# A change to a kernel

A Trainium2 kernel in raw Bass. Each change is traced through the code before it is run; then its result is given, and at the end why.

## The inputs

From the reference program:

~~~python
kernel_name = 'mk_seq_preln_d1_jaxref_r4_f8d974'
~~~

The reference program's inputs, by name, type and shape:

~~~text
L0_attn_x: float32 [4, 1024, 256]
L0_attn_ln_g: float32 [256]
L0_attn_ln_b: float32 [256]
L0_attn_Wq: float32 [256, 1024]
L0_attn_Wk: float32 [256, 1024]
L0_attn_Wv: float32 [256, 1024]
L0_attn_Wo: float32 [1024, 256]
L0_ffn_w1: float32 [1024, 256]
L0_ffn_b1: float32 [1024]
L0_ffn_w2: float32 [256, 1024]
L0_ffn_b2: float32 [256]
~~~

## The kernel

This version passes the check below. Parts that the changes do not touch are left out, as marked.

~~~python
from contextlib import ExitStack
import concourse.bass as bass
from concourse import mybir
P = 128
ALU = mybir.AluOpType
ACT = mybir.ActivationFunctionType
F32 = mybir.dt.float32
F16 = mybir.dt.float16
BATCH, SEQ, DM = 4, 1024, 256
HEADS, HD, RANK = 16, 64, 8
CHUNK = P
CPB = SEQ // CHUNK
PAIRS_B = CPB // 2
NCH = BATCH * CPB
PAIRS = HEADS // 2
KT = DM // P
HALF = HD // 2
FF = 1024
FT = FF // P
BANK = 512
RIDGE, LN_EPS, SCALE, DECAY = 1e-4, 1e-5, 0.125, 0.9
GROUP = 4
LAG = PAIRS_B + 1
ALL_PAIRS = NCH // 2
CUTS = (1, LAG, LAG + 1, LAG + 2, ALL_PAIRS)
SWEEPS = [(0, 0), (0, 1), (1, 0), (0, 2), (1, 1), (0, 3), (1, 2), (1, 3)]
PROGRAM = [("project", 0), ("load", 0), ("sweep", 0, HALF), ("project", 1), ("load", 1), ("schur", 0), ("load", 2),
           ("sweep", 1, HALF), ("project", 2), ("load", 3), ("sweep", 2, HALF), ("schur", 1), ("sweep", 3, 8), ("load", 4),
           ("joint", 0, 2, 3, 6), ("joint", 2, 4, 4, 8), ("load", 5), ("schur", 2), ("load", 6), ("sweep", 5, 12),
           ("fused", 4, 5, 5, 4, 0), ("fused", 5, 6, 5, 6, None), ("fused", 6, 7, 6, 8, None), ("schur", 3),
           ("sweep", 6, 12), ("load", 7), ("fused", 7, 8, 6, 2, None), ("fused", 8, 9, 7, 4, 1),
           ("fused", 9, 11, 7, 6, None),
           ("fused", 11, 12, None, 0, None), ("fused", 12, 13, None, 0, 2), ("fused", 13, 16, None, 0, None),
           ("fused", 16, 17, None, 0, 3), ("fused", 17, 21, None, 0, None)]
PRODUCT_STEPS = (1, 2, 4, 5, 7, 8)
BESIDE = ALL_PAIRS - PAIRS_B
NZ_BANK, WR_BANK, OT_BANKS = (6, 0), (6, 1), ((7, 6), (3, 4))
SLOTS = {0: (0, 0, 0, 0), 2: (1, 1, 0, 0), 4: (1, 1, 2, 0), 5: (1, 1, 2, 1), 6: (1, 1, 3, 1), 8: (1, 2, 3, 2)}
def merged(program):
    stages = []
    for stage, *at in program:
        if stage in ("load", "sweep"):
            continue
        if stage in ("joint", "fused"):
            if stages and stages[-1][0] == stage:
                stages[-1] = (stage, stages[-1][1], at[1])
            else:
                stages.append((stage, at[0], at[1]))
        else:
            stages.append((stage, *at))
    return stages
def build(nc, x, ln_g, ln_b, Wq, Wk, Wv, Wo, w1, b1, w2, b2, out):
    x_rows = x.rearrange("b s d -> (b s) d")
    x_groups = x_rows.rearrange("(g k p) d -> g p k d", p=P, k=GROUP)
    out_chunks = out.rearrange("b s d -> (b s) d").rearrange("(c p) d -> c p d", p=P)
    def scratch(name, shape):
        return nc.dram_tensor(name, shape, F32, kind="Internal").ap()
    xhat_d = scratch("xhat_d", [NCH, P, DM])
    res_d = scratch("res_d", [NCH, P, DM])
    gc_d = scratch("gc_d", [NCH, PAIRS, 2 * HD, 2 * HD])
    q_d = scratch("q_d", [NCH, P, PAIRS, P])
    schur_d = scratch("schur_d", [NCH, P, P])
    inv_d = [scratch(f"inv{k}_d", [NCH, PAIRS, 2, HALF, HALF]) for k in range(2)]
    z_d = scratch("z_d", [NCH, P, 2 * HD])
    yt_d = scratch("yt_d", [NCH, P, 2 * P])
    m_d = scratch("m_d", [2 * NCH, PAIRS, RANK, RANK])
    minv_d = scratch("minv_d", [2 * NCH, PAIRS, RANK, RANK])
    with ExitStack() as ctx:
        def sb(name, shape, dt=F32):
            return ctx.enter_context(nc.sbuf_tensor(name, shape, dt))
        def sem(name):
            return ctx.enter_context(nc.semaphore(name))
        bank = [ctx.enter_context(nc.psum_tensor(f"bank{n}", [P, BANK], F32)) for n in range(8)]
        wqkv = sb("wqkv", [P, 3, KT, HEADS * HD])
        wo = sb("wo", [P, PAIRS, DM])
        s1t = sb("s1t", [P, KT, FF], F16)
        s2t = sb("s2t", [P, FT, DM], F16)
        ident = sb("ident", [P, P])
        ident16 = sb("ident16", [P, P], F16)
        ones = sb("ones", [P, P])
        diag = sb("diag", [P, KT, P])
        gain = sb("gain", [P, KT])
        bias = sb("bias", [P, KT])
        b1c = sb("b1c", [P, FT])
        b2r = sb("b2r", [P, DM])
        alpha1 = sb("alpha1", [P, FT])
        alpha2 = sb("alpha2", [P, KT])
        alpha2r = sb("alpha2r", [P, DM])
        half_neg = sb("half_neg", [P, GROUP])
        work = sb("work", [P, 4, HALF * HALF])
        w1n = work[:, 0:2, :].rearrange("p a n -> p (a n)").rearrange("p (t d) -> p t d", d=DM)
        w2n = work[:, 2:4, :]
        early = sb("early", [P, 3 * 2 * GROUP * DM])
        xg, lng, hatg = (early[:, 2 * GROUP * DM * n:2 * GROUP * DM * (n + 1)].rearrange(
            "p (a k d) -> p a k d", a=2, k=GROUP) for n in range(3))
        stats = sb("stats", [P, GROUP, 6])
        mv = sb("mv", [P, GROUP, 2])
        mv2 = sb("mv2", [P, GROUP, 2])
        veps = sb("veps", [P, GROUP])
        veps2 = sb("veps2", [P, GROUP])
        rstd = sb("rstd", [P, GROUP])
        rstd2 = sb("rstd2", [P, GROUP])
        xh = sb("xh", [P, 2, DM])
# ... lines 104 to 120 left out
        def late(*dims):
            size = 1
            for n in dims:
                size *= n
            part = early[:, used[0]:used[0] + size]
            used[0] += size
            assert used[0] <= early.shape[1]
            return part.rearrange("p (a b) -> p a b", a=dims[0]) if len(dims) == 2 else part
# ... lines 129 to 170 left out
        ln_step = sem("ln_step")
        veps_ready = sem("veps_ready")
        rstd_ready = sem("rstd_ready")
        hat_ready = sem("hat_ready")
        ln_stored = [sem(f"ln_stored{g}") for g in range(NCH // GROUP)]
        xhat_loaded = [sem(f"xhat_loaded{n}") for n in range(2)]
        xnt_ready = sem("xnt_ready")
        xnt_copied = sem("xnt_copied")
        kvq_ready = sem("kvq_ready")
        kvq_copied = sem("kvq_copied")
        gc_ready = sem("gc_ready")
        gc_copied = sem("gc_copied")
        gc_stored = [sem(f"gc_stored{n}") for n in range(2)]
        q_stored = [sem(f"q_stored{n}") for n in range(2)]
        blocks_loaded = [sem(f"blocks_loaded{n}") for n in range(2)]
        t_ready = sem("t_ready")
        t_copied = sem("t_copied")
        eye_placed = sem("eye_placed")
        turned_ready, turned_copied = sem("turned_ready"), sem("turned_copied")
        schur_ready = sem("schur_ready")
        schur_copied = sem("schur_copied")
        schur_stored = [sem(f"schur_stored{n}") for n in range(2)]
        sweep_loaded = [sem(f"sweep_loaded{n}") for n in range(2)]
        swept = sem("swept")
        inverted = sem("inverted")
        mirrored = sem("mirrored")
        inv_stored = [sem(f"inv_stored{k}") for k in range(len(SWEEPS))]
        solve_loaded = [sem(f"solve_loaded{n}") for n in range(2)]
        y_ready, y_copied = sem("y_ready"), sem("y_copied")
        g1_ready, r1_done = sem("g1_ready"), sem("r1_done")
        w2_ready, w2_copied = sem("w2_ready"), sem("w2_copied")
        g2_ready, r2_done = sem("g2_ready"), sem("r2_done")
        w_ready, w_copied = sem("w_ready"), sem("w_copied")
        wbd_copied = sem("wbd_copied")
        wbdt_ready, wbdt_copied = sem("wbdt_ready"), sem("wbdt_copied")
        y2_ready, y2_copied = sem("y2_ready"), sem("y2_copied")
        z_ready, z_copied = sem("z_ready"), sem("z_copied")
        m_ready, m_copied = sem("m_ready"), sem("m_copied")
        yt_ready, yt_copied = sem("yt_ready"), sem("yt_copied")
        factors_stored = [sem(f"factors_stored{n}") for n in range(2)]
        m_loaded = sem("m_loaded")
        m_inverted = sem("m_inverted")
        minv_stored = [sem(f"minv_stored{n}") for n in range(BATCH)]
        apply_loaded = [sem(f"apply_loaded{n}") for n in range(2)]
        nz_ready, nz_copied = sem("nz_ready"), sem("nz_copied")
        wr_ready = sem("wr_ready")
        state_cleared = sem("state_cleared")
        state_done = sem("state_done")
        ot_ready, ot_copied = sem("ot_ready"), sem("ot_copied")
        wo_ready = sem("wo_ready")
        x2_done = sem("x2_done")
        x2b_done = sem("x2b_done")
        ln3_step = sem("ln3_step")
        ve3_ready, rs3_ready, x3_ready = sem("ve3_ready"), sem("rs3_ready"), sem("x3_ready")
        y3t_ready, y3t_copied = sem("y3t_ready"), sem("y3t_copied")
        h_ready, h_copied = sem("h_ready"), sem("h_copied")
        high_done, low_done = sem("high_done"), sem("low_done")
        ident16_done = sem("ident16_done")
        o_ready, scaled, o_done = sem("o_ready"), sem("scaled"), sem("o_done")
        out_stored = [sem(f"out_stored{n}") for n in range(2)]
        block = ctx.enter_context(nc.Block())
        def wait(eng, s, value):
            if isinstance(value, int) and value <= 0:
                return
            eng.wait_ge(s, value)
        def each_pair(eng, first, last, body):
            if first == 0:
                for par in range(2):
                    body(0, par)
                first = 1
            with eng.Fori(first, last) as i:
                for par in range(2):
                    body(i, par)
        def each_two_pairs(eng, b, body):
            first = PAIRS_B // 2 * b
            if first == 0:
                for v in range(2):
                    body(v, v)
                first = 1
            with eng.Fori(first, PAIRS_B // 2 * (b + 1)) as g:
                for v in range(2):
                    body(2 * g + v, v)
        def schur_columns(v):
            return slice(HALF * (1 + v), HALF * (2 + v))
        def fused_pairs(eng, lo, hi, chunk):
            while lo < hi:
                stop = min([cut for cut in CUTS if cut > lo] + [hi])
                stop = min(stop, hi)
                has_a, has_b, has_e = lo < ALL_PAIRS, lo >= LAG, lo > LAG
                def pair(i):
                    for par in range(2):
                        chunk((i, par) if has_a else None, (i - LAG, par) if has_b else None,
                              ((i - LAG, 0) if has_b and par else (i - LAG - 1, 1) if has_e else None))
                if stop - lo == 1:
                    pair(lo)
                else:
                    with eng.Fori(lo, stop) as i:
                        pair(i)
                lo = stop
        LAST = (ALL_PAIRS - 1, 1)
        @block.sync
        def _(sp):
            sp.dma_start(gain[:], ln_g.rearrange("(t p) -> p t", p=P), allow_slow_non_contiguous=True).then_inc(consts_loaded, 16)
            sp.dma_start(bias[:], ln_b.rearrange("(t p) -> p t", p=P), allow_slow_non_contiguous=True).then_inc(consts_loaded, 16)
            sp.dma_start(b1c[:], b1.rearrange("(t p) -> p t", p=P), allow_slow_non_contiguous=True).then_inc(consts_loaded, 16)
            sp.dma_start(w1n, w1.rearrange("(t p) d -> p t d", p=P)).then_inc(ffw_loaded, 16)
            sp.dma_start(w2n, w2.rearrange("(t p) h -> p t h", p=P)).then_inc(ffw_loaded, 16)
            for n, w in enumerate((Wk, Wv, Wq)):
                sp.dma_start(wqkv[:, n], w.rearrange("(t p) h -> p t h", p=P)).then_inc(qkv_loaded, 16)
            sp.dma_start(wo[:], Wo.rearrange("(h p) d -> p h d", p=P)).then_inc(qkv_loaded, 16)
            sp.dma_start(b2r[:], b2.rearrange("(a d) -> a d", a=1).broadcast_to([P, DM])).then_inc(b2_loaded, 16)
            def store_gc(i, par):
                wait(sp, gc_copied, 2 * (2 * i + par + 1))
                sp.dma_start(gc_d[bass.ds(2 * i + par, 1)].rearrange("c h r n -> (c r) h n"), gc[:, par]
                             ).then_inc(gc_stored[par], 16)
            def store_q(i, par):
                wait(sp, kvq_copied, 6 * (2 * i + par + 1))
                sp.dma_start(q_d[bass.ds(2 * i + par, 1)].rearrange("a p h r -> (a p) h r"),
                             qt[:, par]).then_inc(q_stored[par], 16)
            def project(i, par, lead):
                c = 2 * i + par
                wait(sp, xnt_ready, c - 1)
                sp.dma_start(xh[:, par], xhat_d[bass.ds(c, 1)].rearrange("a p d -> (a p) d")).then_inc(xhat_loaded[par], 16)
                if not lead or par == 1:
                    if not lead:
                        store_gc(i - 1, par)
                    store_q(i if par else i - 1, 1 - par)
            def blocks(i, par, which, s):
                dst = (pbd, sbd)[which]
                for a in range(2):
                    lo = HD * a + HALF * which
                    sp.dma_start(dst[lo:lo + HALF, par, :, lo:lo + HALF],
                                 inv_d[which][bass.ds(2 * i + par, 1), :, a].rearrange("c h i j -> (c i) h j")
                                 ).then_inc(s, 16)
            def load_gram(i, par, s):
                src = gc_d[bass.ds(2 * i + par, 1)].rearrange("c h r n -> (c r) h n")
                sp.dma_start(gct[:, par], src).then_inc(s, 16)
                for a in range(2):
                    sl = slice(HD * a, HD * (a + 1))
                    sp.dma_start(gbd[sl, par, :, sl], src[sl, :, 0:HD]).then_inc(s, 16)
            def store_schur(i, par):
                wait(sp, schur_copied, 2 * i + par + 1)
                sp.dma_start(schur_d[bass.ds(2 * i + par, 1)].rearrange("c p n -> (c p) n"), sch[:, par]
                             ).then_inc(schur_stored[par], 16)
            def load_schur(i, v):
                for par in range(2):
                    c = 2 * i + par
                    wait(sp, t_ready, c - 1)
                    wait(sp, schur_ready, c - 3)
                    sp.dma_start(gct[:, par, :, schur_columns(v)], gc_d[bass.ds(c, 1), :, :, HALF:HD].rearrange(
                        "c h r n -> (c r) h n")).then_inc(blocks_loaded[par], 16)
                    blocks(i, par, 0, blocks_loaded[par])
            def solve(i, par):
                c = 2 * i + par
                wait(sp, w_ready, c - 1)
                wait(sp, r2_done, c - 1)
                load_gram(i, par, solve_loaded[par])
                blocks(i, par, 0, solve_loaded[par])
                blocks(i, par, 1, solve_loaded[par])
            def store_factors(i, par):
                c = 2 * i + par
                wait(sp, yt_copied, c + 1)
                sp.dma_start(yt_d[bass.ds(c, 1)].rearrange("a r n -> (a r) n"), yts[:, par]).then_inc(factors_stored[par], 16)
                wait(sp, z_copied, c + 1)
                sp.dma_start(z_d[bass.ds(c, 1)].rearrange("a r n -> (a r) n"), zs[:, par]).then_inc(factors_stored[par], 16)
                wait(sp, m_copied, c + 1)
                for a in range(2):
                    sl = slice(RANK * a, RANK * (a + 1))
                    sp.dma_start(m_d[bass.ds(2 * c + a, 1)].rearrange("a h r n -> (a r) h n"),
                                 ms[sl, par].rearrange("r (h n) -> r h n", h=PAIRS)[:, :, sl]).then_inc(factors_stored[par], 16)
# ... lines 341 to 357 left out
            def store_out(i, par):
                c = 2 * i + par
                wait(sp, o_done, c + 1)
                sp.dma_start(out_chunks[bass.ds(c, 1)].rearrange("a p d -> (a p) d"), yo[:, par]).then_inc(out_stored[par], 16)
            def project_all(b):
                first, last = PAIRS_B * b, PAIRS_B * (b + 1)
                sp.wait_ge(ln_stored[2 * b], 32)
                for par in range(2):
                    project(first, par, True)
                for par in range(2):
                    project(first + 1, par, False)
                sp.wait_ge(ln_stored[2 * b + 1], 32)
                with sp.Fori(first + 2, last) as i:
                    for par in range(2):
                        project(i, par, False)
                store_gc(last - 1, 0)
                store_q(last - 1, 1)
                store_gc(last - 1, 1)
            def schur_all(b, solved):
                first, last = PAIRS_B * b, PAIRS_B * (b + 1)
                for n in range(2):
                    sp.wait_ge(gc_stored[n], 16 * last)
                sp.wait_ge(inv_stored[SWEEPS.index((0, b))], 16)
                wait(sp, w_ready, solved)
                wait(sp, r2_done, solved)
                load_schur(first, 0)
                for i in range(first + 1, last):
                    load_schur(i, i % 2)
                    for par in range(2):
                        store_schur(i - 1, par)
                for par in range(2):
                    store_schur(last - 1, par)
            def solve_inputs(n):
                if n % PAIRS_B == 0 and n < ALL_PAIRS:
                    for k in range(2):
                        sp.wait_ge(inv_stored[SWEEPS.index((k, n // PAIRS_B))], 64 if k else 16)
            def apply_inputs(n):
                if n >= LAG and (n - LAG) % PAIRS_B == 0:
                    sp.wait_ge(minv_stored[(n - LAG) // PAIRS_B], 16)
                    if n == LAG:
                        for m in range(2):
                            sp.wait_ge(q_stored[m], 16 * NCH // 2)
            def fused(lo, hi, projected, formed):
                sp.wait_ge(schur_ready, formed)
                for n in range(2):
                    sp.wait_ge(gc_stored[n], 8 * projected)
                def loads(i, par, has_a, has_b):
                    if has_a:
                        solve(i, par)
                    if has_b:
                        load_apply(i - LAG, par)
                def stores(i, par, has_a, has_e):
                    if has_a:
                        store_factors(i, par)
                    if has_e:
                        store_out(*((i - LAG, 0) if par else (i - LAG - 1, 1)))
                n = lo
                while n < hi:
                    solve_inputs(n)
                    apply_inputs(n)
                    cuts = [c for c in range(n + 1, hi) if c in CUTS or c % PAIRS_B == 0 or (c - LAG) % PAIRS_B == 0
                            or c == ALL_PAIRS + 1 or c == lo + 1]
                    stop = min(cuts + [hi])
                    has_a, has_b = n < ALL_PAIRS, n >= LAG
                    def pair(i):
                        loads(i, 0, has_a, has_b)
                        if n > lo:
                            stores(i - 1, 1, n <= ALL_PAIRS, n - 1 >= LAG)
                        loads(i, 1, has_a, has_b)
                        stores(i, 0, has_a, n > LAG)
                    if stop - n == 1:
                        pair(n)
                    else:
                        with sp.Fori(n, stop) as i:
                            pair(i)
                    n = stop
                stores(hi - 1, 1, hi - 1 < ALL_PAIRS, hi - 1 >= LAG)
            def joint(lo, hi, projected, formed):
                sp.wait_ge(schur_ready, formed)
                for g in range(2):
                    sp.wait_ge(ln_stored[2 * (BATCH - 1) + g], 32)
                solve_inputs(lo)
                def loads(i, par):
                    solve(i, par)
                    c = 2 * (i + BESIDE) + par
                    wait(sp, xnt_ready, c - 1)
                    sp.dma_start(xh[:, par], xhat_d[bass.ds(c, 1)].rearrange("a p d -> (a p) d")).then_inc(xhat_loaded[par], 16)
                def stores(i, par, lead):
                    if not lead:
                        store_gc(*((i + BESIDE, 0) if par else (i + BESIDE - 1, 1)))
                    store_factors(i, par)
                    store_q(i + BESIDE, par)
# ... lines 450 to 455 left out
                stores(lo + 1, 0, False)
                with sp.Fori(lo + 2, hi) as i:
                    loads(i, 0)
                    stores(i - 1, 1, False)
                    loads(i, 1)
                    stores(i, 0, False)
                stores(hi - 1, 1, False)
                store_gc(hi + BESIDE - 1, 1)
            sp.wait_ge(zeroed, 12)
            projected = formed = solved = 0
            for stage, *at in merged(PROGRAM):
# ... lines 467 to 472 left out
                elif stage == "joint":
                    joint(*at, projected, formed)
                    projected += CPB
                    solved = 2 * at[1]
                elif stage == "fused":
                    fused(*at, projected, formed)
                    solved = 2 * min(at[1], ALL_PAIRS)
            store_out(*LAST)
# ... lines 481 to 484 left out
        def _(pool):
# ... lines 486 to 495 left out
            for g in range(NCH // GROUP):
# ... lines 497 to 504 left out
                if g + 2 < NCH // GROUP:
                    pool.dma_start(xg[:, g % 2], x_groups[g + 2]).then_inc(x_loaded[g % 2], 16)
            def load(k):
                which, b = SWEEPS[k]
                chunks = slice(CPB * b, CPB * (b + 1))
# ... lines 510 to 513 left out
                dst = work[:, 2 * (k % 2), :].rearrange("p (i j) -> p i j", i=HALF)
                if which == 0:
                    src = gc_d[chunks, :, :, 0:HALF].rearrange("c h (s r) n -> (c h s) r n", s=2)[:, 0:HALF]
                    pool.dma_start(dst, src).then_inc(sweep_loaded[k % 2], 16)
                else:
                    for g in range(4):
                        pool.dma_start(dst[HALF * g:HALF * (g + 1)],
                                       schur_d[chunks].rearrange("c (a i) n -> (c a) i n", i=HALF)
                                       [:, :, HALF * g:HALF * (g + 1)]).then_inc(sweep_loaded[k % 2], 16)
            def finish(k):
                which, b = SWEEPS[k]
                pool.wait_ge(inverted, k + 1)
                if k >= 1:
                    pool.wait_ge(inv_stored[k - 1], 64 if SWEEPS[k - 1][0] else 16)
                src = work[:, 2 * (k % 2), :].rearrange("p (i j) -> p i j", i=HALF)
                nc.gpsimd.affine_select(out=upper[:], in_=src, compare_op=ALU.is_ge, fill=0.0, base=0,
                                        pattern=[[-1, HALF], [1, HALF]], channel_multiplier=0).then_inc(mirrored, 1)
                nc.gpsimd.affine_select(out=lower[:], in_=src.rearrange("p i j -> p j i"), compare_op=ALU.is_gt,
                                        fill=0.0, base=0, pattern=[[1, HALF], [-1, HALF]],
                                        channel_multiplier=0).then_inc(mirrored, 1)
                pool.wait_ge(mirrored, 3 * k + 2)
                nc.gpsimd.tensor_tensor(upper[:], upper[:], lower[:], ALU.add).then_inc(mirrored, 1)
                pool.wait_ge(mirrored, 3 * k + 3)
                if which == 0:
                    pool.dma_start(inv_d[0][CPB * b:CPB * (b + 1)].rearrange("c h s i j -> (c h s) (i j)"),
                                   upper[:].rearrange("p i j -> p (i j)")).then_inc(inv_stored[k], 16)
                else:
                    for g in range(4):
                        pool.dma_start(inv_d[1][CPB * b:CPB * (b + 1), 2 * g:2 * g + 2].rearrange(
                            "c u s i j -> c (u s) (i j)"), upper[HALF * g:HALF * (g + 1)].rearrange("p i j -> p (i j)")
                                       ).then_inc(inv_stored[k], 16)
            pool.wait_ge(sgn_copied, 8)
            def norm3(i, par):
                c = 2 * i + par
                wait(pool, ve3_ready, c + 1)
                nc.gpsimd.tensor_tensor(rs3[:], ve3[:], half_neg[:, 0:1], ALU.pow).then_inc(rs3_ready, 1)
            def small_load(b):
                for n in range(2):
                    pool.wait_ge(factors_stored[n], 64 * PAIRS_B * (b + 1))
                if b:
                    pool.wait_ge(minv_stored[b - 1], 16)
                pool.dma_start(msw[:, 0], m_d[2 * CPB * b:2 * CPB * (b + 1)].rearrange("c h i j -> (c h) i j")
                               ).then_inc(m_loaded, 16)
            def small_finish(b):
                pool.wait_ge(m_inverted, b + 1)
                pool.dma_start(minv_d[2 * CPB * b:2 * CPB * (b + 1)].rearrange("c h i j -> (c h) (i j)"),
                               msw[:, 0].rearrange("p i j -> p (i j)")).then_inc(minv_stored[b], 16)
            swept_so_far = [0] * len(SWEEPS)
            def advance(k, pivots):
                swept_so_far[k] += pivots
                if swept_so_far[k] == HALF:
                    finish(k)
            def norm(a, b, e):
                if b:
                    norm3(*b)
            for stage, *at in PROGRAM:
                if stage == "load":
                    load(*at)
                elif stage == "sweep":
                    advance(*at)
                elif stage == "joint":
                    lo, hi, k, pivots = at
                    advance(k, 2 * (hi - lo) * pivots)
                elif stage == "fused":
                    lo, hi, k, pivots, small = at
                    if small is None:
                        if lo >= LAG:
                            fused_pairs(pool, lo, hi, norm)
                    else:
                        small_load(small)
                        if lo >= LAG:
                            norm3(lo - LAG, 0)
                        small_finish(small)
                        if lo >= LAG:
                            norm3(lo - LAG, 1)
                    if k is not None:
                        advance(k, 2 * (hi - lo) * pivots)
        @block.scalar
        def _(act):
            act.wait_ge(ffw_loaded, 32)
            for t in range(FT):
                if t:
                    act.wait_ge(abs_done, t)
                nc.scalar.activation(absw[:, 0:DM], w1n[:, t], ACT.Abs, accum_out=alpha1[:, t:t + 1]).then_inc(abs_done, 1)
            for t in range(KT):
                act.wait_ge(abs_done, FT + t)
                nc.scalar.activation(absw, w2n[:, t], ACT.Abs, accum_out=alpha2[:, t:t + 1]).then_inc(abs_done, 1)
            act.wait_ge(abs_done, FT + KT)
            nc.scalar.activation(w1n, w1n, ACT.Sign).then_inc(sign_done, 1)
            nc.scalar.activation(w2n, w2n, ACT.Sign).then_inc(sign_done, 1)
            nc.scalar.mul(alpha1[:], alpha1[:], 1.0 / DM).then_inc(alpha_done, 1)
            nc.scalar.mul(alpha2[:], alpha2[:], 1.0 / FF).then_inc(alpha_done, 1)
            act.wait_ge(alpha_done, 2)
            act.wait_ge(zeroed, 2)
            for t in range(KT):
                nc.scalar.activation(diag[:, t], ident[:], ACT.Copy, scale=alpha2[:, t:t + 1]).then_inc(diag_done, 1)
            for n in range(8):
                act.wait_ge(sgn_ready, n + 1)
                if n < 4:
                    dst = s1t[:, n // 2, (n % 2) * BANK:(n % 2 + 1) * BANK]
                else:
                    dst = s2t[:, 2 * (n - 4):2 * (n - 3)].rearrange("p t d -> p (t d)")
                nc.scalar.copy(dst, bank[n][:]).then_inc(sgn_copied, 1)
            act.wait_ge(alpha_bcast, 1)
            nc.scalar.copy(alpha2r[:], bank[0][:, 0:DM]).then_inc(alpha_row, 1)
            nc.scalar.copy(ident16[:], ident[:]).then_inc(ident16_done, 1)
            act.wait_ge(consts_loaded, 48)
            def copy_gc(i, par):
                c = 2 * i + par
                wait(act, gc_stored[par], 16 * i)
                for j in range(2):
                    wait(act, gc_ready, 2 * c + j + 1)
                    nc.scalar.copy(gc[:, par, 4 * j:4 * j + 4].rearrange("p h n -> p (h n)"), bank[4 + j][:]
                                   ).then_inc(gc_copied, 1)
            def project(i, par, lead):
                c = 2 * i + par
                wait(act, xnt_ready, c + 1)
                for t in range(KT):
                    ins = nc.scalar.activation(xnt[:, par, t], bank[0][:, P * t:P * (t + 1)], ACT.Identity,
                                               scale=gain[:, t:t + 1], bias=bias[:, t:t + 1])
                ins.then_inc(xnt_copied, 1)
                if not lead or par == 1:
                    copy_gc(i if par else i - 1, 1 - par)
                for n in range(6):
                    if n == 4:
                        wait(act, q_stored[par], 16 * i)
                    wait(act, kvq_ready, 6 * c + n + 1)
                    if n < 4:
                        dst = kv[:, par, n // 2, (n % 2) * BANK:(n % 2 + 1) * BANK]
                    else:
                        dst = qt[:, par, 4 * (n - 4):4 * (n - 3)].rearrange("p h r -> p (h r)")
# ... lines 645 to 660 left out
            def project_step(i, par, lead, n):
# ... lines 662 to 668 left out
                elif n in (3, 6):
                    if not lead:
                        j = n // 3 - 1
                        wait(act, gc_stored[1 - par], 16 * (i if par else i - 1))
# ... lines 673 to 675 left out
                else:
# ... lines 677 to 684 left out
                    nc.scalar.copy(dst, bank[6 + m % 2][:]).then_inc(kvq_copied, 1)
            def chunk(a, b, e, step=lambda n: None):
                def flat(t):
                    return t.rearrange("p h n -> p (h n)")
# ... lines 689 to 696 left out
                def copy_nz():
                    wait(act, nz_ready, d + 1)
                    nc.scalar.mul(flat(nz[:]), bank[NZ_BANK[not a]][0:2 * RANK, :], -1.0).then_inc(nz_copied, 1)
                def gelu(n):
                    for t in range(4 * n, 4 * n + 4):
                        if t % 4 == 0:
                            wait(act, h_ready, 2 * f + n + 1)
                        nc.scalar.activation(ht[:, t], bank[6 + n][:, P * (t % 4):P * (t % 4 + 1)], ACT.Gelu,
                                             scale=alpha1[:, t:t + 1], bias=b1c[:, t:t + 1]).then_inc(h_copied, 1)
                def high(n):
                    act.wait_ge(h_copied, FT * f + 4 * n + 4)
                    nc.scalar.copy(hsplit[:, 0, 4 * n:4 * n + 4], ht[:, 4 * n:4 * n + 4]).then_inc(high_done, 1)
# ... lines 709 to 712 left out
                step(1)
                if b and not a:
                    copy_nz()
                if e:
# ... lines 717 to 724 left out
                if e:
                    high(0)
                    gelu(1)
                    high(1)
                if a and b:
                    copy_nz()
                if a:
# ... lines 732 to 747 left out
                if b:
                    for n in range(2):
                        wait(act, ot_ready, 2 * d + n + 1)
                        nc.scalar.mul(ot[:, 4 * n:4 * n + 4].rearrange("p h r -> p (h r)"), bank[OT_BANKS[not a][n]][:],
                                      SCALE).then_inc(ot_copied, 1)
                if a:
# ... lines 754 to 767 left out
            def project_all(b):
                first, last = PAIRS_B * b, PAIRS_B * (b + 1)
                for par in range(2):
                    project(first, par, True)
                with act.Fori(first + 1, last) as i:
                    for par in range(2):
                        project(i, par, False)
                copy_gc(last - 1, 1)
            for stage, *at in merged(PROGRAM):
                if stage == "project":
# ... lines 778 to 790 left out
                elif stage == "joint":
                    lo, hi = at
                    def beside(solved, attended, fed, lead=False):
                        i, par = solved
                        chunk(solved, None, None, lambda n: project_step(i + BESIDE, par, lead, n))
                    for par in range(2):
                        beside((lo, par), None, None, par == 0)
                    fused_pairs(act, lo + 1, hi, beside)
                    last = hi + BESIDE
                    act.wait_ge(gc_stored[1], 16 * (last - 1))
                    for j in range(2):
                        act.wait_ge(gc_ready, 4 * last - 1 + j)
                        nc.scalar.copy(gc[:, 1, 4 * j:4 * j + 4].rearrange("p h n -> p (h n)"), bank[5][:]
                                       ).then_inc(gc_copied, 1)
                elif stage == "fused":
                    fused_pairs(act, *at, chunk)
            chunk(None, None, LAST)
        @block.vector
        def _(dve):
            V = nc.vector
            dve.wait_ge(zeroed, 4)
            step = [0]
            def link(ins):
                step[0] += 1
                ins.then_inc(ln_step, 1)
            def settle():
                dve.wait_ge(ln_step, step[0])
            def statistics(src, moments, var_eps):
                for k in range(GROUP):
                    link(V.bn_stats(stats[:, k], src[:, k]))
                settle()
                for k in range(GROUP):
                    link(V.bn_aggr(moments[:, k], stats[:, k]))
                settle()
                V.tensor_scalar(var_eps, moments[:, :, 1], LN_EPS, None, ALU.add).then_inc(veps_ready, 1)
            for g in range(NCH // GROUP):
                n = g % 2
# ... lines 828 to 844 left out
            def pivot(src, dst, size, strips, count, wait_first):
                n = size
                if wait_first is not None:
                    dve.wait_ge(swept, wait_first)
                V.reciprocal(piv[:], src[:, 0, 0:1]).then_inc(swept, 1)
                dve.wait_ge(swept, count + 1)
                V.tensor_scalar(prow[:, 1:n], src[:, 0, 1:n], piv[:], None, ALU.mult).then_inc(swept, 1)
                V.tensor_scalar(dst[:, 0:n - 1, n - 1], src[:, 0, 1:n], piv[:], None, ALU.mult).then_inc(swept, 1)
                V.tensor_scalar(dst[:, n - 1, n - 1:n], piv[:], -1.0, None, ALU.mult).then_inc(swept, 1)
                dve.wait_ge(swept, count + 2)
                at = 0
# ... lines 856 to 867 left out
            STRIPS = [(0, 16), (16, 31)]
            PER = 4 + 2 * len(STRIPS)
            def square(k, n):
                return work[:, 2 * (k % 2) + n, :].rearrange("p (i j) -> p i j", i=HALF)
            def begin(k):
                dve.wait_ge(sweep_loaded[k % 2], 16 * sum(4 if SWEEPS[m][0] else 1 for m in range(k % 2, k + 1, 2)))
                dg = work[:, 2 * (k % 2), 0:HALF * HALF:HALF + 1]
                V.tensor_scalar(dg, dg, RIDGE, None, ALU.add).then_inc(swept, 1)
                if k < 2:
                    V.memset(square(k, 1)[:], 0.0).then_inc(swept, 1)
                    done[0] += 1
                done[0] += 1
            pivoted = [0] * len(SWEEPS)
            def pivots_of(k, first, number, count):
                for t in range(number):
                    n = (first + t) % 2
                    pivot(square(k, n), square(k, 1 - n), HALF, STRIPS, count + t * PER, count + t * PER)
            def advance(k, number):
                pivoted[k] += number
                if pivoted[k] == HALF:
                    dve.wait_ge(swept, done[0])
                    V.tensor_copy(piv[:], piv[:]).then_inc(inverted, 1)
                    dve.wait_ge(inverted, k + 1)
            def sweep(k, number):
                if pivoted[k] == 0:
                    begin(k)
                base = done[0]
                with dve.Fori(0, number // 2) as t:
                    pivots_of(k, 0, 2, t * (2 * PER) + base)
                done[0] += number * PER
                advance(k, number)
            def small_sweep(b, half):
                a, z = msw[:, 0], msw[:, 1]
# ... lines 901 to 918 left out
            def chunk(a, b, e, slot):
                def banked(n, width):
                    return bank[n][:].rearrange("p (h n) -> p h n", n=width)
# ... lines 922 to 924 left out
                def decay():
                    wait(dve, wr_ready, d + 1)
                    for s in range(2):
                        sl = slice(HD * s, HD * (s + 1))
                        V.scalar_tensor_tensor(out=state[sl, q, :, sl], in0=state[sl, 1 - q, :, sl], scalar=DECAY,
                                               in1=banked(WR_BANK[not a], HD)[sl], op0=ALU.mult, op1=ALU.add
                                               ).then_inc(state_done, 1)
                if b and not a:
                    decay()
                if a:
# ... lines 935 to 948 left out
                slot(1)
                if a and b:
                    decay()
                if e:
# ... lines 953 to 959 left out
                if b:
# ... lines 961 to 967 left out
                    wait(dve, ln3_step, 4 * d + 2)
                    V.tensor_scalar(ve3[:], mv3[:, 1:2], LN_EPS, None, ALU.add).then_inc(ve3_ready, 1)
                    V.tensor_tensor(x2b[:], x2[:], b2r[:], ALU.add).then_inc(x2b_done, 1)
                    wait(dve, rs3_ready, d + 1)
# ... lines 972 to 975 left out
                slot(3)
            def fused(lo, hi, k, number, small=None):
                if lo >= LAG and (lo - LAG) % PAIRS_B == 0:
                    b = (lo - LAG) // PAIRS_B
                    wait(dve, ot_ready, 2 * CPB * b)
                    V.memset(state[:, 1], 0.0).then_inc(state_cleared, 1)
                    dve.wait_ge(state_cleared, b + 1)
                if k is not None and pivoted[k] == 0:
                    begin(k)
                base = done[0]
                each = number * PER
                spread = SLOTS[number]
                def beside(at_a, at_b, at_e):
                    pair, par = at_a or (at_b[0] + LAG, at_b[1])
                    start = (base - 2 * lo * each + par * each) + pair * (2 * each) if number else 0
                    def slot(n):
                        ahead = sum(spread[:n])
                        pivots_of(k, par * number + ahead, spread[n], start + ahead * PER)
                    def slot_with_small(n):
                        if spread[n]:
                            pivots_of(k, par * number + sum(spread[:n]), spread[n], done[0])
                            done[0] += spread[n] * PER
                        if par == 0 and n in (1, 2):
                            small_sweep(small, n - 1)
                    chunk(at_a, at_b, at_e, slot if small is None else slot_with_small)
                fused_pairs(dve, lo, hi, beside)
                if small is None:
                    done[0] += 2 * (hi - lo) * each
                if k is not None:
                    advance(k, 2 * (hi - lo) * number)
            ready = False
            for stage, *at in PROGRAM:
                if stage == "sweep":
                    sweep(*at)
                elif stage in ("joint", "fused"):
                    if not ready:
                        dve.wait_ge(alpha_row, 1)
                        dve.wait_ge(zeroed, 12)
                        dve.wait_ge(b2_loaded, 16)
                        ready = True
                    fused(*at)
            chunk(None, None, LAST, lambda n: None)
        @block.tensor
        def _(pe):
# ... lines 1020 to 1036 left out
            def half_gram(par, j, dst):
                for h in range(8 * j, 8 * j + 8):
                    cols = slice(HD * h, HD * (h + 1))
                    lo = HD * (h % 2)
                    at = 2 * HD * (h // 2 % 4)
                    ins = mm(dst[lo:lo + HD, at:at + 2 * HD], kv[:, par, 0, cols], kv[:, par, :, cols], start=True, stop=True)
                ins.then_inc(gc_ready, 1)
            def product(par, n, dst):
                if n < 4:
                    for t in range(KT):
                        ins = mm(dst[:], xnt[:, par, t], wqkv[:, n // 2, t, (n % 2) * BANK:(n % 2 + 1) * BANK],
                                 start=t == 0, stop=t == KT - 1)
                else:
                    for h in range(4):
                        cols = slice(P * (4 * (n - 4) + h), P * (4 * (n - 4) + h + 1))
                        for t in range(KT):
                            ins = mm(dst[:, P * h:P * (h + 1)], wqkv[:, 2, t, cols], xnt[:, par, t],
                                     start=t == 0, stop=t == KT - 1)
                ins.then_inc(kvq_ready, 1)
            def gram(i, par):
                c = 2 * i + par
                wait(pe, kvq_copied, 6 * c + 4)
                for j in range(2):
                    wait(pe, gc_copied, 2 * c + j - 1)
                    half_gram(par, j, bank[4 + j])
            def project(i, par, lead):
# ... lines 1063 to 1067 left out
                ins.then_inc(xnt_ready, 1)
                if not lead or par == 1:
                    gram(i if par else i - 1, 1 - par)
                wait(pe, xnt_copied, c + 1)
# ... lines 1072 to 1097 left out
            def project_step(i, par, lead, n):
# ... lines 1099 to 1105 left out
                elif n in (3, 6):
                    if not lead:
                        j = n // 3 - 1
                        wait(pe, kvq_copied, 6 * c - 2)
# ... lines 1110 to 1112 left out
                else:
# ... lines 1114 to 1116 left out
                    product(par, m, bank[6 + m % 2])
            def chunk(a, b, e, step=lambda n: None):
                def at(n, h, w=HD):
                    return bank[n][:, w * h:w * (h + 1)]
# ... lines 1121 to 1128 left out
                def inverse_applied():
                    wait(pe, apply_loaded[q], 96 * (j + 1))
                    if a:
                        wait(pe, h_copied, FT * d - 4)
                    else:
                        pe.wait_ge(yt_copied, NCH)
                    for h in range(PAIRS):
                        m = mbd[:, q].rearrange("p h n -> p (h n)") if h == 0 else mbd[:, q, h]
                        ins = mm(bank[NZ_BANK[not a]][0:m.shape[1], HD * h:HD * (h + 1)], m, zl[:, q, h],
                                 start=True, stop=True)
                    ins.then_inc(nz_ready, 1)
                def operator():
                    wait(pe, nz_copied, d + 1)
                    if not a:
                        pe.wait_ge(y2_copied, NCH)
                    for h in range(PAIRS):
                        ins = mm(at(WR_BANK[not a], h), ytl[:, q, h], nz[:, h], start=True, stop=True)
                    ins.then_inc(wr_ready, 1)
                def attend():
                    wait(pe, state_done, 2 * (d + 1))
                    if a:
                        wait(pe, h_copied, FT * d)
                    else:
                        pe.wait_ge(z_copied, NCH)
                        pe.wait_ge(m_copied, NCH)
                    for n in range(2):
                        for h in range(4 * n, 4 * n + 4):
                            ins = mm(bank[OT_BANKS[not a][n]][:, P * (h % 4):P * (h % 4 + 1)], state[:, q, h], qt[:, q, h],
                                     start=True, stop=True)
                        ins.then_inc(ot_ready, 1)
                def hidden(n):
                    for t in range(4 * n, 4 * n + 4):
                        for k in range(KT):
                            for part in range(2):
                                ins = mm(bank[6 + n][:, P * (t % 4):P * (t % 4 + 1)], s1t[:, k, P * t:P * (t + 1)],
                                         y3t[:, part, k], start=k + part == 0, stop=k + part == KT)
                    ins.then_inc(h_ready, 1)
                def output(n):
                    for t in range(4 * n, 4 * n + 4):
                        wait(pe, low_done, 2 * f + n + 1)
                        for part in range(2):
                            ins = mm(bank[5][:, 0:DM], hsplit[:, part, t], s2t[:, t], start=t + part == 0,
                                     stop=t + part == FT)
                    if n:
                        ins.then_inc(o_ready, 1)
                def project_out(n):
                    for h in range(4 * n, 4 * n + 4):
                        wait(pe, ot_copied, 2 * d + n + 1)
                        ins = mm(bank[5][:, 0:DM], ot[:, h], wo[:, h], start=h == 0, stop=h == PAIRS - 1)
                    if n:
                        ins.then_inc(wo_ready, 1)
                def factor(h):
                    o = 32 * (h // 2)
                    return y2bd[:, h % 2, o:o + 2 * RANK]
# ... lines 1183 to 1188 left out
                step(0)
                if b and not a:
                    inverse_applied()
                    operator()
# ... lines 1193 to 1216 left out
                if e:
                    hidden(1)
                if b and not a:
                    attend()
                if a:
# ... lines 1222 to 1225 left out
                step(3)
                if a and b:
                    inverse_applied()
                if a:
# ... lines 1230 to 1234 left out
                if e:
                    output(0)
                if a and b:
                    operator()
                if e:
# ... lines 1240 to 1248 left out
                step(5)
                if a and b:
                    attend()
                if a:
# ... lines 1253 to 1283 left out
            def project_all(b):
                first, last = PAIRS_B * b, PAIRS_B * (b + 1)
                for par in range(2):
                    project(first, par, True)
                with pe.Fori(first + 1, last) as i:
                    for par in range(2):
                        project(i, par, False)
                gram(last - 1, 1)
            projected = formed = 0
            applied = 0
            for stage, *at in merged(PROGRAM):
# ... lines 1295 to 1303 left out
                elif stage == "joint":
                    pe.wait_ge(gc_copied, 2 * projected)
                    pe.wait_ge(kvq_copied, 6 * projected)
                    pe.wait_ge(schur_copied, formed)
                    lo, hi = at
                    def beside(solved, attended, fed, lead=False):
                        i, par = solved
                        chunk(solved, None, None, lambda n: project_step(i + BESIDE, par, lead, n))
                    for par in range(2):
                        beside((lo, par), None, None, par == 0)
                    fused_pairs(pe, lo + 1, hi, beside)
                    last = 2 * (hi + BESIDE)
                    pe.wait_ge(kvq_copied, 6 * last)
                    for j in range(2):
                        pe.wait_ge(gc_copied, 2 * last - 2 + j)
                        half_gram(1, j, bank[5])
                    projected += CPB
                elif stage == "fused":
                    pe.wait_ge(gc_copied, 2 * projected)
                    pe.wait_ge(kvq_copied, 6 * projected)
                    pe.wait_ge(schur_copied, formed)
                    pe.wait_ge(ident16_done, 1)
                    fused_pairs(pe, *at, chunk)
                    applied = 2 * max(at[1] - LAG, 0)
            chunk(None, None, LAST)
_INS = ["L0_attn_x", "L0_attn_ln_g", "L0_attn_ln_b", "L0_attn_Wq", "L0_attn_Wk", "L0_attn_Wv", "L0_attn_Wo",
        "L0_ffn_w1", "L0_ffn_b1", "L0_ffn_w2", "L0_ffn_b2"]
def kernel(**inputs):
    import numpy as _np
    import concourse.bacc as _bacc
    from concourse import mybir as _mybir
    from concourse.bass_utils import run_bass_kernel_spmd as _run
    nc = _bacc.Bacc("TRN2", target_bir_lowering=False, num_devices=1)
    arrays, args = {}, []
    for name in _INS:
        a = _np.ascontiguousarray(inputs[name])
        arrays[f"in_{name}_dram"] = a
        args.append(nc.dram_tensor(f"in_{name}_dram", a.shape, _mybir.dt.from_np(a.dtype), kind="ExternalInput").ap())
    args.append(nc.dram_tensor("out_0_dram", (BATCH, SEQ, DM), _mybir.dt.float32, kind="ExternalOutput").ap())
# ... lines 1343 to 1346 left out
~~~

## The check

Each version is built for the chip and then run in the instruction-level simulator with its race detector on. The run must end, and the outputs must be finite and agree with the reference within bounds. A version can fail by a data race, a semaphore race, a deadlock, NaN or inf, wrong values, a read of memory that it has not written, or a refusal by the build. The simulator fills memory that was never written with NaN and refuses most reads of bytes that still belong to an earlier tile.

## Change 1, to the kernel above

~~~diff
--- before.py
+++ after.py
@@ -576,6 +576,12 @@
                     advance(k, 2 * (hi - lo) * pivots)
                 elif stage == "fused":
                     lo, hi, k, pivots, small = at
+                    ends = k is not None and swept_so_far[k] + 2 * (hi - lo) * pivots == HALF
+                    if small is None and ends and hi - lo == 1 and lo >= LAG:
+                        norm3(lo - LAG, 0)
+                        advance(k, 2 * pivots)
+                        norm3(lo - LAG, 1)
+                        continue
                     if small is None:
                         if lo >= LAG:
                             fused_pairs(pool, lo, hi, norm)
~~~

### Trace

1. The diff has one hunk, in the gpsimd block's loop over `PROGRAM`. It adds the flag `ends`. For a fused stage with `small is None`, one pair, `lo >= LAG` and a sweep that completes there, the order becomes `norm3(lo - LAG, 0)`, `advance(k, 2 * pivots)`, `norm3(lo - LAG, 1)`, then `continue`. It touches `rs3`, `ve3`, `upper`, `lower`, `work`, `inv_d` and the semaphores `ve3_ready`, `rs3_ready`, `inverted`, `mirrored`, `inv_stored`. No shape or allocation changes.

2. Constants: `CPB = 1024 // 128 = 8`, `PAIRS_B = 4`, `LAG = 5`, `NCH = 32`, `ALL_PAIRS = 16`, `HALF = 32`.

3. Which stages take the new branch? The running sums in `swept_so_far` give:
 - k=3 reaches 8 + 2·2·6 = 32 in a joint stage, and k=4 reaches 2·2·8 = 32 in a joint stage; neither is affected.
 - k=5 has 12, then 2·1·4 = 8 in (4,5), making 20, then (5,6,5,6,None) adds 12, making 32. There `hi - lo == 1` and `lo = 5 >= 5`, so the branch is taken.
 - k=6 has 16 from (6,7), 12 from its sweep, then 4 from (7,8,6,2,None), making 32. The branch is taken with lo=7.
 - k=7 has 8 from (8,9), then 24 from (9,11,7,6,None), making 32, but that stage spans two pairs and keeps the old path.

4. Is the pivot count passed correctly? The old call was `advance(k, 2 * (hi - lo) * number)` in form; on this engine `2 * (hi - lo) * pivots`, which for one pair is `2 * pivots`. For k=5 that is 12, so `swept_so_far[5]` becomes 32 and `finish(5)` is emitted. The `continue` prevents a second call. The accounting closes here.

5. Are the norm calls complete? The old path, `fused_pairs(pool, 5, 6, norm)`, passes b=(0,0) and b=(0,1), so `norm3(0, 0)` and `norm3(0, 1)`. The new path emits both, with `finish(5)` between them.

6. Operands: `finish` and `norm3` use the same instructions and SBUF or DRAM operands as before, so no engine or memory rule is newly involved. The tiles `upper` and `lower` are disjoint from `rs3` and `ve3` by name.

7. What does `finish(5)` wait for? Its first line is `pool.wait_ge(inverted, k + 1)`, so `inverted >= 6`. The increment is on the vector engine, in its own `advance`: `V.tensor_copy(piv[:], piv[:]).then_inc(inverted, 1)`, reached when `pivoted[k] == HALF`. One increment per sweep gives 5 after k=0..4, and the sixth is needed.

8. When is the sixth issued? The vector stream walks the unmerged `PROGRAM`. For (5,6,5,6) it runs `fused_pairs(dve, lo, hi, beside)` and only afterwards `advance(k, 2 * (hi - lo) * number)`. With lo=5, `pair(5)` emits two chunks: a=(5,0), b=(0,0) and a=(5,1), b=(0,1). Both precede the sixth increment.

9. Does the second chunk need the delayed pool instruction? In the vector `chunk`, under `if b:`, stand `.then_inc(ve3_ready, 1)` and `wait(dve, rs3_ready, d + 1)`. The line defining `d` is left out. The pool counterpart waits `ve3_ready` for `c + 1` and increments `rs3_ready` once per chunk, so the handshake is one-to-one by attended chunk.
 - b=(0,0): `ve3_ready` becomes 1, the pool's `norm3(0, 0)` raises `rs3_ready` to 1, and the vector engine proceeds.
 - b=(0,1): `ve3_ready` becomes 2 and the vector engine waits for `rs3_ready >= 2`.

10. The only printed producer of the second `rs3_ready` increment is `norm3(0, 1)`, now queued behind `finish(5)`. The pool sits at `inverted >= 6` with `inverted` at 5; the vector engine sits at `rs3_ready >= 2` with it at 1. The Trainium skill's PSUM page states that these engine queues are strict FIFO, so neither stream can step past its wait. This is a cycle of two waits.

11. Could the small-matrix branch show the same ordering to be harmless? There `small_finish` waits on `m_inverted`, and the vector side calls `small_sweep` from slots of the `par == 0` chunk, before the second norm is needed. That ordering differs from `inverted`, which follows the whole pair.

12. The second site, (7,8,6,2), has the same form: `inverted >= 7` against the handshake for b=(2,1). It is not reached.

13. Forecast: the first stall is at stage (5,6), independent of timing, since each engine holds the increment the other needs. No new unordered access precedes it. The run is expected not to end.

Verdict before the run: it deadlocks (chance of passing: 2 in 100).

### Result

The version deadlocked.

~~~text
DeadlockException: Deadlock detected!
simulate(): machine quiescent with 37 timeline(s) still parked — deadlock:
  core 0 I-1873: parked on SemWait { wait: SyncWait { sync_type: semaphore, id: 153, ant_name: Some("inverted"), wait_mode: sem_ge_imm, wait_value: Some(6), wait_reg: None }, receive_overhead_ns: 8 }
  core 0 I-3076: parked on SemWait { wait: SyncWait { sync_type: semaphore, id: 210, ant_name: Some("y3t_ready"), wait_mode: sem_ge_imm, wait_value: Some(2), wait_reg: None }, receive_overhead_ns: 8 }
  core 0 I-5220: parked on SemWait { wait: SyncWait { sync_type: semaphore, id: 208, ant_name: Some("rs3_ready"), wait_mode: sem_ge_imm, wait_value: Some(2), wait_reg: None }, receive_overhead_ns: 7 }
[cut]
~~~

## Trying a fix

Step 10 found it: I-1873, `inverted` at 6, is `finish(5)`; I-5220, `rs3_ready` at 2, is the vector engine in chunk (5,1); I-3076 is likely downstream; the message is cut. A repair must finish the sweep before that vector wait; otherwise the new Pool order must go.

~~~diff
--- before.py
+++ after.py
@@ -992,10 +992,16 @@
                 each = number * PER
                 spread = SLOTS[number]
+                ends = (small is None and k is not None and hi - lo == 1 and lo >= LAG
+                        and pivoted[k] + 2 * number == HALF)
                 def beside(at_a, at_b, at_e):
                     pair, par = at_a or (at_b[0] + LAG, at_b[1])
                     start = (base - 2 * lo * each + par * each) + pair * (2 * each) if number else 0
                     def slot(n):
-                        ahead = sum(spread[:n])
-                        pivots_of(k, par * number + ahead, spread[n], start + ahead * PER)
+                        shares = (0, number, 0, 0) if ends and par else spread
+                        ahead = sum(shares[:n])
+                        pivots_of(k, par * number + ahead, shares[n], start + ahead * PER)
+                        if ends and par and n == 1:
+                            done[0] += 2 * each
+                            advance(k, 2 * number)
                     def slot_with_small(n):
                         if spread[n]:
@@ -1006,7 +1012,7 @@
                     chunk(at_a, at_b, at_e, slot if small is None else slot_with_small)
                 fused_pairs(dve, lo, hi, beside)
-                if small is None:
+                if small is None and not ends:
                     done[0] += 2 * (hi - lo) * each
-                if k is not None:
+                if k is not None and not ends:
                     advance(k, 2 * (hi - lo) * number)
             ready = False
~~~

In stages (5,6) and (7,8), `slot(1)` of the second chunk now runs its 6 or 2 pivots and raises `inverted` before `wait(dve, rs3_ready, d + 1)`, so `finish` can run between the norms. The total in `done[0]` and the pivot parity stay as they were, and `advance` runs once. The remaining risk is a left-out line before `slot(1)` that depends on the second norm; the handshake by attended chunk makes that unlikely. Chance of passing: 90 in 100.

The patched version passed the check.

The run confirms that sweeps 5 and 6 can end with `finish` between the two norms; the patched version was not run on a chip. The patch cures the fault and keeps the Pool order. It gives up the spread of the second chunk's pivots over `SLOTS`. For stage (7,8) one pivot moves from slot 0 needlessly, since its slots end at `slot(1)`. No hunk ran alone.

## Why change 1 failed

A wait may stand ahead of an increment on one in-order engine only if the wait's producer can be reached without that increment. The rule follows from the code and from the Trainium skill's PSUM page, which calls the VectorE and GpSimdE queues strict FIFO.

Before the change the order `fused_pairs(pool, lo, hi, norm)`, then `advance`, protected these lines. A chip would hang in the same cycle (not run).

The trace in hindsight. The forecast was right, and steps 8 to 10 decided it. Step 7 is slightly off: the first line of `finish` is `which, b = SWEEPS[k]`, and `pool.wait_ge(inverted, k + 1)` is its first wait. Step 9 took `d` as the chunk index though its definition is left out; the parked value 2 bears that out. Step 11 leans on `small_sweep`, partly left out, and the position of slot 2 is not printed; nothing depends on it. The second site of step 12 was not reached in the failing run. The patched version passes through it with the same Pool order, because the sweep now ends inside the second chunk, ahead of the wait for the norm.

To carry over. When a change moves a blocking wait ahead of a handshake increment on one engine, check whether the engine that satisfies the wait must first receive that increment; here `finish` needed the end of a pair whose second chunk needed the second `norm3`.
